# A change to a kernel

A Trainium2 kernel in Tile. Each change is traced through the code before it is run; then its result is given, and at the end why.

## The kernel

This version passes the check below. Lines that stand in the diff are not repeated here, as marked.

~~~python
from contextlib import ExitStack
import concourse.bass as bass
import concourse.tile as tile
from concourse import mybir
from concourse.bass import ts
from concourse.masks import make_identity
from concourse._compat import with_exitstack
F32 = mybir.dt.float32
BF16 = mybir.dt.bfloat16
I32 = mybir.dt.int32
I8 = mybir.dt.int8
AF = mybir.ActivationFunctionType
ALU = mybir.AluOpType
AX = mybir.AxisListType
PSUM = bass.MemoryType.PSUM
DRAM = bass.MemoryType.DRAM
P = 128
CLIP = 10.0
EPS = 1e-5
SLOPE = 0.2
FAR = -(2.0**127)
ABOVE, NONE = 64.0, -128.0
@with_exitstack
def tile_adj_attention__then__gat(
# ... lines 25 to 38 stand in the diff
    W: bass.AP,
    a: bass.AP,
    out: bass.AP,
):
    nc = tc.nc
    B, N, F = x.shape
    H, D = 4, 64
    CHUNK = 256
    KC = F // P
    NT = N // P
    IB = 512
# ... lines 50 to 62 stand in the diff
    nc.vector.tensor_copy(ident_h, ident)
    ones = const.tile([P, P], F32, name="ones")
# ... lines 65 to 220 stand in the diff
                            kT[h * D : (h + 1) * D, hp, ts(c, P)],
                            qT[h * D : (h + 1) * D, hp, :],
# ... lines 223 to 378 stand in the diff
        )
    args.append(nc.dram_tensor("out_0_dram", arrays["in_x_dram"].shape, F32, kind="ExternalOutput").ap())
    with tile.TileContext(nc) as tc:
        tile_adj_attention__then__gat(tc, *args)
    r = _run(nc, [arrays], core_ids=[0])
    return r.results[0]["out_0_dram"]
~~~

## The check

Each version is built for the chip and then run in the instruction-level simulator with its race detector on. The run must end, and the outputs must be finite and agree with the reference within bounds. A version can fail by a data race, a semaphore race, a deadlock, NaN or inf, wrong values, a read of memory that it has not written, or a refusal by the build. The simulator fills memory that was never written with NaN and refuses most reads of bytes that still belong to an earlier tile. Tile gives a tile its slot at its first write; tiles of one tag take their slots in the order in which the code first writes them, while other ready work may be reordered; a deadlock over slots is found when the kernel is built.

## Change 1, to the kernel above

~~~diff
--- before.py
+++ after.py
@@ -25,14 +25,16 @@
     ctx: ExitStack,
     tc: tile.TileContext,
     x: bass.AP,
+    xT: bass.AP,
     adj: bass.AP,
-    Wq: bass.AP,
+    adjT: bass.AP,
+    WqT: bass.AP,
     bq: bass.AP,
-    Wk: bass.AP,
+    WkT: bass.AP,
     bk: bass.AP,
-    Wv: bass.AP,
+    WvT: bass.AP,
     bv: bass.AP,
-    Wo: bass.AP,
+    WoT: bass.AP,
     bo: bass.AP,
     gamma: bass.AP,
     beta: bass.AP,
@@ -50,13 +52,22 @@
     NIB = N // IB
     TPB = IB // P
     NPAIR = H // 2
-    CPT = CHUNK // P
+    NCH = N // CHUNK
     DH = D // 2
+    HT = NT // 2
+    HN = N // 2
     QSCALE = 1.0 / D**0.5
     const = ctx.enter_context(tc.tile_pool(name="const", bufs=1))
     dram = ctx.enter_context(tc.tile_pool(name="dram", bufs=1, space=DRAM))
-    ps_2 = ctx.enter_context(tc.tile_pool(name="ps_2", bufs=3, space=PSUM))
+    dram3 = ctx.enter_context(tc.tile_pool(name="dram3", bufs=3, space=DRAM))
+    ps_s = ctx.enter_context(tc.tile_pool(name="ps_s", bufs=2, space=PSUM))
+    ps_u = ctx.enter_context(tc.tile_pool(name="ps_u", bufs=1, space=PSUM))
     ps_m = ctx.enter_context(tc.tile_pool(name="ps_m", bufs=2, space=PSUM))
+    one = ctx.enter_context(tc.tile_pool(name="one", bufs=1))
+    two = ctx.enter_context(tc.tile_pool(name="two", bufs=2))
+    three = ctx.enter_context(tc.tile_pool(name="three", bufs=3))
+    eight = ctx.enter_context(tc.tile_pool(name="eight", bufs=8))
+    ctx.enter_context(tc.manual_schedule())
     ident = const.tile([P, P], F32, name="ident")
     make_identity(nc, ident)
     ident_h = const.tile([P, P], BF16, name="ident_h")
@@ -65,156 +76,441 @@
     nc.vector.memset(ones, 1.0)
     nhalf = const.tile([P, TPB], F32, name="nhalf")
     nc.vector.memset(nhalf, -0.5)
+    shifts = const.tile([P, 3], F32, name="shifts")
+    nc.vector.memset(shifts[:, 0:1], -CLIP)
+    nc.vector.memset(shifts[:, 1:2], NONE)
+    nc.vector.memset(shifts[:, 2:3], -1.0)
+    def load_w(name, w):
+        t = const.tile([P, KC, F], F32, name=f"WT_{name}")
+        nc.sync.dma_start(out=t, in_=w.rearrange("(k p) o -> p k o", p=P))
+        return t
+    def load_c(name, v):
+        t = const.tile([P, KC], F32, name=name)
+        nc.sync.dma_start(out=t, in_=v.rearrange("(k p) -> p k", p=P))
+        return t
+    def xT_tile(b, ib, name):
+        t = three.tile([P, KC, IB], F32, tag="xT", name=f"xT_{name}{b}_{ib}")
+        nc.sync.dma_start(out=t, in_=xT[b, :, ts(ib, IB)].rearrange("(k p) n -> p k n", p=P))
+        return t
+    WT = {"k": load_w("k", WkT)}
+    first_xT = [xT_tile(0, ib, "k") for ib in range(2)]
+    WT["q"] = load_w("q", WqT)
+    bk_c = load_c("bk_c", bk)
+    bq_c = load_c("bq_c", bq)
+    nc.vector.tensor_scalar_mul(bq_c, bq_c, QSCALE)
+    mask = [dram.tile([NIB, 2, P, HT, IB], I8, name=f"mask{n}") for n in range(2)]
+    far = dram.tile([NT, 2, P, HN], BF16, name="far")
+    def mask_block(n, ib, hf, name):
+        t = two.tile([P, HT, IB], I8, tag=f"mask{n}", name=f"mk{n}_{name}")
+        nc.sync.dma_start(out=t, in_=mask[n][ib, hf])
+        return t
+    def raw_block(ib, hf, pieces):
+        raw = one.tile([P, HT, IB], I32, tag="wh", name=f"raw{ib}_{hf}")
+        w = HT // pieces
+        for i in range(pieces):
+            c0 = hf * HT + i * w
+            nc.sync.dma_start(
+                out=raw[:, ts(i, w), :],
+                in_=adjT[c0 * P : (c0 + w) * P, ts(ib, IB)].rearrange("(c p) q -> p c q", p=P),
+            )
+        return raw
+    def make_mask(n, m, raw, ib, hf, i, w):
+        r = slice(i, i + w)
+        nc.vector.tensor_scalar(m[:, r, :], raw[:, r, :], 0.0, None, (ALU.not_equal, ALU.is_gt)[n])
+        if n == 1:
+            for c in range(i, i + w):
+                t = hf * HT + c - ib * TPB
+                if 0 <= t < TPB:
+                    nc.vector.tensor_max(m[:, c, ts(t, P)], m[:, c, ts(t, P)], ident_h)
+        lo, hi = ((-CLIP, CLIP), (NONE, ABOVE))[n]
+        nc.scalar.activation(m[:, r, :], m[:, r, :], AF.Identity, bias=shifts[:, n : n + 1], scale=hi - lo)
+    def masks_made():
+        raw, m0 = first_raw, first_m0
+        for ib in range(NIB):
+            for hf in range(2):
+                if (ib, hf) != (0, 0):
+                    while beat < HT * (2 * ib + hf - 1):
+                        yield
+                    raw = raw_block(ib, hf, 1)
+                    m0 = two.tile([P, HT, IB], I8, tag="mask0", name=f"mk0_0_{ib}_{hf}")
+                    blocks0[ib, hf] = m0
+                    yield
+                    for i in range(0, HT, 4):
+                        make_mask(0, m0, raw, ib, hf, i, 4)
+                        yield
+                nc.sync.dma_start(out=mask[0][ib, hf], in_=m0)
+                m1 = two.tile([P, HT, IB], I8, tag="mask1", name=f"mb1_{ib}_{hf}")
+                for i in range(0, HT, 4):
+                    make_mask(1, m1, raw, ib, hf, i, 4)
+                    yield
+                nc.sync.dma_start(out=mask[1][ib, hf], in_=m1)
+    def far_made():
+        for it in range(NT):
+            raw = one.tile([P, N], I32, tag="sj_row", name=f"rawf{it}")
+            nc.sync.dma_start(out=raw, in_=adj[ts(it, P), :])
+            yield
+            yield
+            for hf in range(2):
+                fb = two.tile([P, HN], BF16, tag="fb", name=f"mf{it}_{hf}")
+                nc.vector.tensor_scalar(fb, raw[:, ts(hf, HN)], 0.0, None, ALU.is_gt)
+                t = it - hf * HT
+                if 0 <= t < HT:
+                    nc.vector.tensor_max(fb[:, ts(t, P)], fb[:, ts(t, P)], ident_h)
+                nc.vector.tensor_scalar(fb, fb, -1.0, -FAR, ALU.add, ALU.mult)
+                nc.sync.dma_start(out=far[it, hf], in_=fb)
+                yield
+    first_raw = raw_block(0, 0, 4)
+    first_xT.append(xT_tile(0, 2, "k"))
+    WT["v"] = load_w("v", WvT)
+    WT["o"] = load_w("o", WoT)
+    bv_c = load_c("bv_c", bv)
     def row_bc(name, v):
         t = const.tile([P, F], F32, name=name)
         nc.sync.dma_start(out=t, in_=v.partition_broadcast(P))
         return t
-    bv_bc = row_bc("bv_bc", bv)
     bo_bc = row_bc("bo_bc", bo)
     gamma_bc = row_bc("gamma_bc", gamma)
     beta_bc = row_bc("beta_bc", beta)
-    bk_c = const.tile([P, KC], F32, name="bk_c")
-    nc.sync.dma_start(out=bk_c, in_=bk.rearrange("(k p) -> p k", p=P))
-    bq_c = const.tile([P, KC], F32, name="bq_c")
-    nc.sync.dma_start(out=bq_c, in_=bq.rearrange("(k p) -> p k", p=P))
-    nc.vector.tensor_scalar_mul(bq_c, bq_c, QSCALE)
-    mask0 = const.tile([P, NT, N], I8, name="mask0")
-    mask1 = const.tile([P, NT, N], I8, name="mask1")
-    far = dram.tile([NT, P, N], BF16, name="far")
-    WT = {}
     W_aug = const.tile([P, KC, F + 2], F32, name="W_aug")
-    a_rep = {}
-    with tc.tile_pool(name="setup", bufs=2) as setup:
-        for name, w in (("q", Wq), ("k", Wk), ("v", Wv), ("o", Wo)):
-            wn = setup.tile([P, KC, F], F32, tag="wn", name=f"wn_{name}")
-            if name == "o":
-                by_half = w.rearrange("(o p) (h k m) -> p o k h m", p=P, h=H, k=2)
-                for o in range(KC):
-                    for k in range(2):
-                        nc.sync.dma_start(
-                            out=wn[:, o, ts(k, P)].rearrange("p (h m) -> p h m", h=H), in_=by_half[:, o, k]
+    nc.sync.dma_start(out=W_aug[:, :, 0:F], in_=W.rearrange("(k p) o -> p k o", p=P))
+    a_bc = []
+    for n in range(2):
+        t = one.tile([P, F], F32, tag=("hx", "ex")[n], name=f"a_bc{n}")
+        nc.sync.dma_start(out=t, in_=a[n * F : (n + 1) * F, :].rearrange("f o -> (f o)").partition_broadcast(P))
+        a_bc.append(t)
+    def weights_made():
+        for n in range(2):
+            for k in range(KC):
+                wa = one.tile([P, F], F32, tag="hr", name=f"wa{n}_{k}")
+                nc.vector.tensor_mul(wa, W_aug[:, k, 0:F], a_bc[n])
+                nc.vector.reduce_sum(W_aug[:, k, F + n : F + n + 1], wa, axis=AX.X)
+            yield
+        pb = ps_m.tile([P, F], F32, tag="m", name="pb")
+        for k in range(KC):
+            rep = one.tile([P, P], F32, tag="hr", name=f"bvr{k}")
+            nc.vector.tensor_scalar(rep, ones, bv_c[:, k : k + 1], None, ALU.mult)
+            nc.tensor.matmul(pb, rep, WT["o"][:, k, :], start=(k == 0), stop=(k == KC - 1))
+        nc.vector.scalar_tensor_tensor(bo_bc, pb, float(NCH), bo_bc, ALU.mult, ALU.add)
+    def proj_T(dst, name, xt, bias, scale, tag):
+        for o in range(NPAIR):
+            pm = ps_m.tile([P, IB], F32, tag="m", name=f"p{tag}_{o}")
+            for k in range(KC):
+                nc.tensor.matmul(pm, WT[name][:, k, ts(o, P)], xt[:, k, :], start=(k == 0), stop=(k == KC - 1))
+            nc.scalar.activation(dst[:, o, :], pm, AF.Identity, bias=bias[:, o : o + 1], scale=scale)
+    def make_kT(b, tiles):
+        kT = one.tile([P, NPAIR, N], F32, tag="kT", name=f"kT{b}")
+        for ib in range(NIB):
+            proj_T(kT[:, :, ts(ib, IB)], "k", tiles[ib], bk_c, 1.0, f"k{b}_{ib}")
+            if len(tiles) < NIB:
+                tiles.append(xT_tile(b, len(tiles), "k"))
+        return kT
+    def make_v(b, tiles):
+        v = one.tile([P, NT, F], F32, tag="v", name=f"v{b}")
+        for ib in range(NIB):
+            for t2 in range(TPB // 2):
+                pv = ps_m.tile([P, 2, F], F32, tag="m", name=f"pv{b}_{ib}_{t2}")
+                for j in range(2):
+                    for k in range(KC):
+                        nc.tensor.matmul(
+                            pv[:, j, :],
+                            tiles[ib][:, k, ts(2 * t2 + j, P)],
+                            WT["v"][:, k, :],
+                            start=(k == 0),
+                            stop=(k == KC - 1),
                         )
-            else:
-                nc.sync.dma_start(out=wn, in_=w.rearrange("(o p) i -> p o i", p=P))
-            pt = ps_m.tile([P, KC, F], F32, tag="m", name=f"pw_{name}")
-            for k in range(KC):
-                for o in range(KC):
-                    nc.tensor.transpose(pt[:, k, ts(o, P)], wn[:, o, ts(k, P)], ident)
-            WT[name] = const.tile([P, KC, F], F32, name=f"WT_{name}")
-            nc.vector.tensor_copy(WT[name], pt)
-        nc.sync.dma_start(out=W_aug[:, :, 0:F], in_=W.rearrange("(k p) o -> p k o", p=P))
-        for n in range(2):
-            a_bc = setup.tile([P, F], F32, tag="a_bc", name=f"a_bc{n}")
-            nc.sync.dma_start(
-                out=a_bc, in_=a[n * F : (n + 1) * F, :].rearrange("f o -> (f o)").partition_broadcast(P)
-            )
-            for k in range(KC):
-                wa = setup.tile([P, F], F32, tag="wa", name=f"wa{n}_{k}")
-                nc.vector.tensor_mul(wa, W_aug[:, k, 0:F], a_bc)
-                nc.vector.reduce_sum(W_aug[:, k, F + n : F + n + 1], wa, axis=AX.X)
-        for name, n, s in (("i", 0, 1.0), ("i2", 0, SLOPE), ("j", 1, 1.0)):
-            a_rep[name] = const.tile([P, KC, P], F32, name=f"a_rep_{name}")
-            for k in range(KC):
-                nc.vector.tensor_scalar(
-                    a_rep[name][:, k, :], ones, W_aug[:, k, F + n : F + n + 1], s, ALU.mult, ALU.mult
-                )
-        for it in range(NT):
-            araw = setup.tile([P, N], I32, tag="araw", name=f"araw{it}")
-            nc.sync.dma_start(out=araw, in_=adj[ts(it, P), :])
-            e0 = setup.tile([P, N], BF16, tag="e0", name=f"e0_{it}")
-            nc.vector.tensor_scalar(e0, araw, 0.0, None, ALU.not_equal)
-            e1 = setup.tile([P, N], BF16, tag="e1", name=f"e1_{it}")
-            nc.vector.tensor_scalar(e1, araw, 0.0, None, ALU.is_gt)
-            nc.vector.tensor_max(e1[:, ts(it, P)], e1[:, ts(it, P)], ident_h)
-            fb = setup.tile([P, N], BF16, tag="fb", name=f"fb{it}")
-            nc.vector.tensor_scalar(fb, e1, -1.0, -FAR, ALU.add, ALU.mult)
-            nc.sync.dma_start(out=far[it], in_=fb)
-            for g in range(2):
-                half = NT // 2
-                for e, m, hi, lo in ((e0, mask0, CLIP, -CLIP), (e1, mask1, ABOVE, NONE)):
-                    pt = ps_m.tile([P, half, P], BF16, tag="m", name=f"pm{it}_{g}")
-                    for c in range(half):
-                        nc.tensor.transpose(pt[:, c, :], e[:, ts(g * half + c, P)], ident_h)
-                    to = m[:, ts(g, half), ts(it, P)]
-                    nc.vector.tensor_scalar(to, pt, hi - lo, lo, ALU.mult, ALU.add)
-    big = ctx.enter_context(tc.tile_pool(name="big", bufs=1))
-    xp = ctx.enter_context(tc.tile_pool(name="xp", bufs=5))
-    wp = ctx.enter_context(tc.tile_pool(name="wp", bufs=2))
-    rp = ctx.enter_context(tc.tile_pool(name="rp", bufs=1))
-    ep = ctx.enter_context(tc.tile_pool(name="ep", bufs=4))
-    sp = ctx.enter_context(tc.tile_pool(name="sp", bufs=3))
+                nc.scalar.copy(v[:, ib * TPB + 2 * t2 : ib * TPB + 2 * t2 + 2, :], pv)
+            if len(tiles) < NIB:
+                tiles.append(xT_tile(b, len(tiles), "v"))
+        return v
+    def make_qT(b, ib, xt):
+        qT = one.tile([P, NPAIR, IB], F32, tag="qT", name=f"qT{b}_{ib}")
+        proj_T(qT, "q", xt, bq_c, QSCALE, f"q{b}_{ib}")
+        return qT
     def stats(src, name):
-        st = sp.tile([P, TPB, 6], F32, tag="st", name=f"st_{name}")
-        mv = sp.tile([P, TPB, 2], F32, tag="mv", name=f"mv_{name}")
+        st = two.tile([P, TPB, 6], F32, tag="st", name=f"st_{name}")
+        mv = two.tile([P, TPB, 2], F32, tag="mv", name=f"mv_{name}")
         for t in range(TPB):
             nc.vector.bn_stats(st[:, t, :], src[:, t, :])
             nc.vector.bn_aggr(mv[:, t, :], st[:, t, :])
-        rstd = sp.tile([P, TPB], F32, tag="rstd", name=f"rstd_{name}")
+        rstd = two.tile([P, TPB], F32, tag="rstd", name=f"rstd_{name}")
         nc.vector.tensor_scalar_add(rstd, mv[:, :, 1], EPS)
         nc.gpsimd.tensor_tensor(rstd, rstd, nhalf, ALU.pow)
         return mv, rstd
-    def normalize(dst, src, name):
-        mv, rstd = stats(src, name)
+    def normalize(dst, mv, rstd):
         for t in range(TPB):
             nc.vector.tensor_scalar(
-                dst[:, t, :], src[:, t, :], mv[:, t, 0:1], rstd[:, t : t + 1], ALU.subtract, ALU.mult
+                dst[:, t, :], dst[:, t, :], mv[:, t, 0:1], rstd[:, t : t + 1], ALU.subtract, ALU.mult
             )
-    def transposed(xs, name):
-        xT = big.tile([P, KC, N], F32, tag="xT", name=name)
-        for ib in range(NIB):
-            for k in range(KC):
-                pt = ps_m.tile([P, TPB, P], F32, tag="m", name=f"p_{name}_{ib}_{k}")
-                for t in range(TPB):
-                    nc.tensor.transpose(pt[:, t, :], xs[ib][:, t, ts(k, P)], ident)
-                nc.scalar.copy(xT[:, k, ts(ib, IB)], pt.rearrange("p t c -> p (t c)"))
-        return xT
     def bc_rows(v):
         return v.unsqueeze(1).to_broadcast([P, TPB, F])
-    for b in range(B):
-        xs = []
-        for ib in range(NIB):
-            xt = xp.tile([P, TPB, F], F32, tag="x", name=f"x{b}_{ib}")
-            nc.sync.dma_start(out=xt, in_=x[b, ts(ib, IB), :].rearrange("(t p) f -> p t f", p=P))
-            xs.append(xt)
-        xT = transposed(xs, f"xT{b}")
-        kT = big.tile([P, NPAIR, N], F32, tag="kT", name=f"kT{b}")
-        for ib in range(NIB):
-            for o in range(NPAIR):
-                pk = ps_m.tile([P, IB], F32, tag="m", name=f"pk{b}_{ib}_{o}")
-                for k in range(KC):
-                    nc.tensor.matmul(
-                        pk, WT["k"][:, k, ts(o, P)], xT[:, k, ts(ib, IB)], start=(k == 0), stop=(k == KC - 1)
-                    )
-                nc.scalar.activation(kT[:, o, ts(ib, IB)], pk, AF.Identity, bias=bk_c[:, o : o + 1])
-        v = big.tile([P, NT, F + 1], F32, tag="v", name=f"v{b}")
-        for c2 in range(NT // 2):
-            pv = ps_m.tile([P, 2, F], F32, tag="m", name=f"pv{b}_{c2}")
+    h_d = dram.tile([B, NIB, P, TPB, F], F32, name="h_d")
+    hT_d = dram.tile([B, NIB, P, KC, IB], F32, name="hT_d")
+    fin_done = [0] * B
+    fins = []
+    def fin(b, ib, ctxT):
+        xt = one.tile([P, TPB, F], F32, tag="x", name=f"x{b}_{ib}")
+        nc.sync.dma_start(out=xt, in_=x[b, ts(ib, IB), :].rearrange("(t p) f -> p t f", p=P))
+        yield
+        y = one.tile([P, TPB, F], F32, tag="y", name=f"y{b}_{ib}")
+        nc.gpsimd.tensor_add(y, xt, bc_rows(bo_bc))
+        nc.gpsimd.tensor_add(xt, xt, bc_rows(beta_bc))
+        for t2 in range(TPB // 2):
+            po = ps_m.tile([P, 2, F], F32, tag="m", name=f"po{b}_{ib}_{t2}")
             for j in range(2):
                 for k in range(KC):
                     nc.tensor.matmul(
-                        pv[:, j, :],
-                        xT[:, k, ts(2 * c2 + j, P)],
-                        WT["v"][:, k, :],
+                        po[:, j, :],
+                        ctxT[:, k, ts(2 * t2 + j, P)],
+                        WT["o"][:, k, :],
                         start=(k == 0),
                         stop=(k == KC - 1),
                     )
-            nc.vector.tensor_add(
-                v[:, ts(c2, 2), 0:F], pv, bv_bc.unsqueeze(1).to_broadcast([P, 2, F])
+            nc.vector.tensor_add(y[:, ts(t2, 2), :], po, y[:, ts(t2, 2), :])
+        mv, rstd = stats(y, f"a{b}_{ib}")
+        yield
+        normalize(y, mv, rstd)
+        nc.gpsimd.tensor_mul(y, y, bc_rows(gamma_bc))
+        nc.gpsimd.tensor_add(y, y, xt)
+        yield
+        mv, rstd = stats(y, f"b{b}_{ib}")
+        yield
+        normalize(y, mv, rstd)
+        nc.sync.dma_start(out=h_d[b, ib], in_=y)
+        yield
+        hT = three.tile([P, KC, IB], F32, tag="xT", name=f"hT{b}_{ib}")
+        for k in range(KC):
+            pt = ps_m.tile([P, TPB, P], F32, tag="m", name=f"pt{b}_{ib}_{k}")
+            for t in range(TPB):
+                nc.tensor.transpose(pt[:, t, :], y[:, t, ts(k, P)], ident)
+            nc.scalar.copy(hT[:, k, :], pt.rearrange("p t c -> p (t c)"))
+        nc.sync.dma_start(out=hT_d[b, ib], in_=hT)
+        fin_done[b] += 1
+    def maxima(b, ib, st):
+        mx = two.tile([P, TPB], F32, tag="mx", name=f"mx{b}_{ib}")
+        m2 = two.tile([P, 2, TPB], F32, tag="m2", name=f"m2{b}_{ib}")
+        fbs = []
+        def fb_load(n):
+            t, hf = n // 2, n % 2
+            fb = two.tile([P, HN], BF16, tag="fb", name=f"fb{b}_{ib}_{n}")
+            nc.sync.dma_start(out=fb, in_=far[ib * TPB + t, hf])
+            fbs.append(fb)
+        fb_load(0)
+        fb_load(1)
+        yield
+        yield
+        for t in range(TPB):
+            for hf in range(2):
+                fb = fbs[2 * t + hf]
+                nc.vector.tensor_tensor_reduce(
+                    out=fb,
+                    in0=st["sj_row"][:, ts(hf, HN)],
+                    in1=fb,
+                    scale=1.0,
+                    scalar=2 * FAR * 0.999,
+                    op0=ALU.add,
+                    op1=ALU.max,
+                    accum_out=m2[:, hf, t : t + 1],
+                )
+                if 2 * t + hf + 2 < 2 * TPB:
+                    fb_load(2 * t + hf + 2)
+            yield
+        s_i = st["sij"][:, ts(ib, TPB), 0]
+        nc.vector.tensor_max(mx, m2[:, 0, :], m2[:, 1, :])
+        nc.vector.tensor_add(mx, mx, s_i)
+        nc.vector.scalar_tensor_tensor(mx, mx, SLOPE, mx, ALU.mult, ALU.max)
+        nc.vector.tensor_sub(m2[:, 0, :], s_i, mx)
+        nc.vector.scalar_tensor_tensor(m2[:, 1, :], s_i, SLOPE, mx, ALU.mult, ALU.subtract)
+        pt = ps_m.tile([2 * TPB, P], F32, tag="m", name=f"pab{b}_{ib}")
+        nc.tensor.transpose(pt, m2.rearrange("p n t -> p (n t)"), ident)
+        rows = two.tile([2 * TPB, P], F32, tag="rows", name=f"abr{b}_{ib}")
+        nc.scalar.copy(rows, pt)
+        ab_d = dram3.tile([2 * TPB, P], F32, tag="ab_d", name=f"ab_d{b}_{ib}")
+        nc.sync.dma_start(out=ab_d, in_=rows)
+        yield
+        ab = two.tile([P, 2, IB], F32, tag="ab", name=f"ab{b}_{ib}")
+        nc.sync.dma_start(
+            out=ab.rearrange("p n q -> p (n q)"),
+            in_=ab_d.rearrange("r c -> (r c)").partition_broadcast(P),
+        )
+        st["ab"][ib] = ab
+        yield
+        yield
+    def fin1(b, ib, hx, acc):
+        hr = one.tile([P, TPB, F], F32, tag="hr", name=f"hr{b}_{ib}")
+        nc.sync.dma_start(out=hr, in_=h_d[b, ib])
+        yield
+        pr = ps_m.tile([P, TPB], F32, tag="m", name=f"pr{b}_{ib}")
+        for t in range(TPB):
+            nc.tensor.matmul(pr[:, t : t + 1], acc[:, ts(t, P)], ones[:, 0:1], start=True, stop=True)
+        r = two.tile([P, TPB], F32, tag="r1", name=f"r1{b}_{ib}")
+        nc.vector.reciprocal(r, pr)
+        for t in range(TPB):
+            nc.vector.tensor_scalar(hx[:, t, :], hx[:, t, :], r[:, t : t + 1], 1.0, ALU.mult, ALU.add)
+        ex = one.tile([P, TPB, F], F32, tag="ex", name=f"ex{b}_{ib}")
+        nc.scalar.activation(ex, hx, AF.Exp, bias=shifts[:, 2:3])
+        yield
+        nc.vector.scalar_tensor_tensor(hx, ex, 1.0, hx, ALU.min, ALU.max)
+        nc.gpsimd.tensor_add(hx, hx, hr)
+        yield
+        mv, rstd = stats(hx, f"c{b}_{ib}")
+        yield
+        normalize(hx, mv, rstd)
+        nc.sync.dma_start(out=out[b, ts(ib, IB), :].rearrange("(t p) f -> p t f", p=P), in_=hx)
+    def product(us, w, wh, c):
+        for t in range(TPB):
+            nc.tensor.matmul(
+                us[:, t, :],
+                w[:, ts(t, P)],
+                wh[:, c, :],
+                start=(c == 0 and t % 2 == 0),
+                stop=(c == NT - 1),
+                skip_group_check=True,
             )
-        for ib in range(NIB):
-            qT = wp.tile([P, NPAIR, IB], F32, tag="q", name=f"qT{b}_{ib}")
-            for o in range(NPAIR):
-                pq = ps_m.tile([P, IB], F32, tag="m", name=f"pq{b}_{ib}_{o}")
-                for k in range(KC):
-                    nc.tensor.matmul(
-                        pq, WT["q"][:, k, ts(o, P)], xT[:, k, ts(ib, IB)], start=(k == 0), stop=(k == KC - 1)
-                    )
-                nc.scalar.activation(qT[:, o, :], pq, AF.Identity, bias=bq_c[:, o : o + 1], scale=QSCALE)
-            ctxT = wp.tile([P, 2, IB], F32, tag="ctx", name=f"ctxT{b}_{ib}")
-            def scores(c):
-                es = []
+    def layer1():
+        late = None
+        for b in range(B):
+            while fin_done[b] < NIB or late:
+                if late:
+                    late()
+                    late = None
+                yield "beat"
+            hts = {}
+            def ht_load(ib):
+                t = three.tile([P, KC, IB], F32, tag="xT", name=f"hTl{b}_{ib}")
+                nc.sync.dma_start(out=t, in_=hT_d[b, ib])
+                hts[ib] = t
+            ht_load(0)
+            yield "beat"
+            wh = one.tile([P, NT, F], F32, tag="wh", name=f"wh{b}")
+            sij = two.tile([P, NT, 2], F32, tag="sij", name=f"sij{b}")
+            for ib in range(NIB):
+                if ib + 1 < NIB:
+                    ht_load(ib + 1)
+                for t in range(TPB):
+                    pw = ps_m.tile([P, F + 2], F32, tag="m", name=f"pw{b}_{ib}_{t}")
+                    for k in range(KC):
+                        nc.tensor.matmul(
+                            pw, hts[ib][:, k, ts(t, P)], W_aug[:, k, :], start=(k == 0), stop=(k == KC - 1)
+                        )
+                    nc.scalar.copy(wh[:, ib * TPB + t, :], pw[:, 0:F])
+                    nc.scalar.copy(sij[:, ib * TPB + t, :], pw[:, F : F + 2])
+                yield "beat"
+            sj = two.tile([P, 2, NT], F32, tag="sj", name=f"sj{b}")
+            nc.vector.tensor_copy(sj[:, 0, :], sij[:, :, 1])
+            nc.vector.tensor_scalar_mul(sj[:, 1, :], sij[:, :, 1], SLOPE)
+            pt = ps_m.tile([NT, P], F32, tag="m", name=f"psj{b}")
+            nc.tensor.transpose(pt, sj[:, 0, :], ident)
+            rows = two.tile([NT, P], F32, tag="rows", name=f"sjr{b}")
+            nc.scalar.copy(rows, pt)
+            sj_d = dram3.tile([NT, P], F32, tag="sj_d", name=f"sj_d{b}")
+            nc.sync.dma_start(out=sj_d, in_=rows)
+            sj_row = one.tile([P, N], F32, tag="sj_row", name=f"sj_row{b}")
+            nc.sync.dma_start(out=sj_row, in_=sj_d.rearrange("r c -> (r c)").partition_broadcast(P))
+            st = {"sij": sij, "sj_row": sj_row, "ab": {}}
+            for _ in maxima(b, 0, st):
+                yield "beat"
+            for ib in range(NIB):
+                nxt = maxima(b, ib + 1, st) if ib + 1 < NIB else iter(())
+                ab = st["ab"][ib]
+                mk = mask_block(1, ib, 0, f"{b}_{ib}_0")
+                mks = [mk, None]
+                us = None
+                acc = None
+                ws = {}
+                for c in range(NT):
+                    if c == 1:
+                        mks[1] = mask_block(1, ib, 1, f"{b}_{ib}_1")
+                    z = two.tile([P, IB], F32, tag="z", name=f"z{b}_{ib}_{c}")
+                    nc.scalar.activation(z, ab[:, 1, :], AF.Identity, bias=sj[:, 1, c : c + 1])
+                    nc.vector.scalar_tensor_tensor(z, ab[:, 0, :], sj[:, 0, c : c + 1], z, ALU.add, ALU.max)
+                    nc.vector.tensor_tensor(z, z, mks[c // HT][:, c % HT, :], ALU.min)
+                    w = three.tile([P, IB], F32, tag="w", name=f"w{b}_{ib}_{c}")
+                    nc.scalar.activation(w, z, AF.Exp)
+                    ws[c] = w
+                    if c == 1:
+                        acc = two.tile([P, IB], F32, tag="acc", name=f"acc{b}_{ib}")
+                        nc.gpsimd.tensor_add(acc, ws[0], ws[1])
+                    elif c:
+                        nc.gpsimd.tensor_add(acc, acc, w)
+                    if late:
+                        late()
+                        late = None
+                    if c:
+                        if c == 1:
+                            us = ps_u.tile([P, TPB, F], F32, tag="us", name=f"us{b}_{ib}")
+                        product(us, ws.pop(c - 1), wh, c - 1)
+                    if c >= 2:
+                        next(nxt, None)
+                    yield "step"
+                for _ in nxt:
+                    yield "beat"
+                def late(b=b, ib=ib, us=us, acc=acc, w=ws.pop(NT - 1), wh=wh):
+                    product(us, w, wh, NT - 1)
+                    hx = one.tile([P, TPB, F], F32, tag="hx", name=f"hx{b}_{ib}")
+                    nc.scalar.copy(hx, us)
+                    fins.append(fin1(b, ib, hx, acc))
+        if late:
+            late()
+    l1 = layer1()
+    l1_live = True
+    agenda = {}
+    beat = 0
+    credit = 0.0
+    RATE = 1.25
+    def at(when, fn):
+        agenda.setdefault(when, []).append(fn)
+    def side(steps):
+        nonlocal l1_live, credit
+        credit = min(credit + steps, 2.0)
+        while l1_live:
+            what = next(l1, None)
+            if what is None:
+                l1_live = False
+            elif what == "step":
+                credit -= 1.0
+                if credit >= 1.0:
+                    continue
+            break
+        for fn in agenda.pop(beat, []):
+            fn()
+        for g in list(fins):
+            if next(g, g) is g:
+                fins.remove(g)
+    first_m0 = two.tile([P, HT, IB], I8, tag="mask0", name="mk0_0_0_0")
+    blocks0 = {(0, 0): first_m0}
+    kT = make_kT(0, first_xT)
+    for i in range(0, HT, 2):
+        make_mask(0, first_m0, first_raw, 0, 0, i, 2)
+    qT = make_qT(0, 0, xT_tile(0, 0, "q"))
+    fins.append(weights_made())
+    fins.append(masks_made())
+    fins.append(far_made())
+    prev = None
+    v = None
+    total = B * NIB * NCH
+    mk0 = {}
+    for J in range(total + 1):
+        b, ib, j = J // (NIB * NCH), J // NCH % NIB, J % NCH
+        live = J < total
+        if live and j == 0:
+            ctxT = one.tile([P, 2, IB], F32, tag="ctx", name=f"ctxT{b}_{ib}")
+        cur = {"b": b, "ib": ib, "j": j, "es": [], "ctxT": ctxT, "v": None, "name": f"{b}_{ib}_{j}"}
+        for half in range(2):
+            c = 2 * j + half
+            if live:
+                if c % HT == 0:
+                    if b == 0:
+                        mk = blocks0[ib, c // HT]
+                    else:
+                        mk = mk0.pop((b, ib, c // HT))
+                if c % HT == 1:
+                    n = (b * NIB + ib) * 2 + c // HT + 1
+                    nb, nib, nhf = n // (2 * NIB), n // 2 % NIB, n % 2
+                    if 0 < nb < B:
+                        mk0[nb, nib, nhf] = mask_block(0, nib, nhf, f"{nb}_{nib}_{nhf}")
+                scs = []
                 for hp in range(NPAIR):
-                    sc = ps_2.tile([P, 2, IB], F32, tag="two", name=f"sc{b}_{ib}_{hp}_{c}")
+                    sc = ps_s.tile([P, 2, IB], F32, tag="sc", name=f"sc{b}_{ib}_{c}_{hp}")
                     for h in range(2):
                         nc.tensor.matmul(
                             sc[:, h, :],
@@ -223,156 +519,111 @@
                             start=True,
                             stop=True,
                         )
-                    cap = mask0[:, c, ts(ib, IB)].unsqueeze(1).to_broadcast([P, 2, IB])
-                    nc.vector.scalar_tensor_tensor(sc, sc, -CLIP, cap, ALU.max, ALU.min)
-                    e = ep.tile([P, 2, IB], F32, tag="e", name=f"e{b}_{ib}_{hp}_{c}")
-                    nc.scalar.activation(e, sc, AF.Exp)
-                    es.append(e)
-                return es
-            ud = {}
-            def values(c, es):
-                j, first, last = c // CPT, c % CPT == 0, c % CPT == CPT - 1
-                if first:
-                    ud["u"] = ps_2.tile([P, 2, IB], F32, tag="two", name=f"u{b}_{ib}_{j}")
-                    ud["d"] = ps_m.tile([P, IB], F32, tag="m", name=f"d{b}_{ib}_{j}")
-                u, d = ud["u"], ud["d"]
-                for part in range(3):
-                    for h in range(H):
-                        rows = slice(h * DH, (h + 1) * DH)
-                        f0 = h * D + part * DH
-                        nc.tensor.matmul(
-                            u[rows, part, :] if part < 2 else d[rows, :],
-                            v[:, c, f0 : f0 + DH] if part < 2 else ones[:, 0:DH],
-                            es[h // 2][:, h % 2, :],
-                            start=first,
-                            stop=last,
+                    scs.append(sc)
+                cap = mk[:, c % HT, :].unsqueeze(1).to_broadcast([P, 2, IB])
+                for hp in range(NPAIR):
+                    nc.vector.scalar_tensor_tensor(scs[hp], scs[hp], -CLIP, cap, ALU.max, ALU.min)
+                for hp in range(NPAIR):
+                    e = eight.tile([P, 2, IB], F32, tag="e", name=f"e{b}_{ib}_{c}_{hp}")
+                    nc.scalar.activation(e, scs[hp], AF.Exp)
+                    cur["es"].append(e)
+            if prev is not None:
+                if half == 0:
+                    prev["un"] = three.tile([P, 2, IB], F32, tag="un", name=f"un{prev['name']}")
+                for part in ((0,), (1, 2))[half]:
+                    m = ps_m.tile([P, IB], F32, tag="m", name=f"u{prev['name']}_{part}")
+                    for i in range(2):
+                        pc = 2 * prev["j"] + i
+                        for h in range(H):
+                            f0 = h * D + part * DH
+                            nc.tensor.matmul(
+                                m[h * DH : (h + 1) * DH, :],
+                                prev["v"][:, pc, f0 : f0 + DH] if part < 2 else ones[:, 0:DH],
+                                prev["es"][2 * i + h // 2][:, h % 2, :],
+                                start=(i == 0),
+                                stop=(i == 1),
+                            )
+                    if part < 2:
+                        nc.scalar.copy(prev["un"][:, part, :], m)
+                    else:
+                        ds = two.tile([P, IB], F32, tag="ds", name=f"ds{prev['name']}")
+                        nc.scalar.copy(ds, m)
+                        dc = two.tile([P, IB // DH], F32, tag="dc", name=f"dc{prev['name']}")
+                        nc.sync.dma_start(
+                            out=dc, in_=ds.rearrange("(h m) (n w) -> h m n w", m=DH, n=DH)[:, 0, :, :]
                         )
-                if last:
-                    r = rp.tile([P, IB], F32, tag="r", name=f"r{b}_{ib}_{j}")
-                    nc.vector.reciprocal(r, d)
-                    r2 = r.unsqueeze(1).to_broadcast([P, 2, IB])
-                    if j == 0:
-                        nc.vector.tensor_mul(ctxT, u, r2)
-                    else:
-                        un = wp.tile([P, 2, IB], F32, tag="un", name=f"un{b}_{ib}_{j}")
-                        nc.vector.tensor_mul(un, u, r2)
-                        nc.gpsimd.tensor_add(ctxT, ctxT, un)
-            pending = []
-            for c in range(NT):
-                pending.append((c, scores(c)))
-                if len(pending) > 1:
-                    values(*pending.pop(0))
-            for args in pending:
-                values(*args)
-            y = wp.tile([P, TPB, F], F32, tag="y", name=f"y{b}_{ib}")
-            for t2 in range(TPB // 2):
-                po = ps_m.tile([P, 2, F], F32, tag="m", name=f"po{b}_{ib}_{t2}")
-                for j in range(2):
-                    for k in range(KC):
-                        nc.tensor.matmul(
-                            po[:, j, :],
-                            ctxT[:, k, ts(2 * t2 + j, P)],
-                            WT["o"][:, k, :],
-                            start=(k == 0),
-                            stop=(k == KC - 1),
-                        )
-                nc.vector.tensor_add(y[:, ts(t2, 2), :], po, xs[ib][:, ts(t2, 2), :])
-            nc.gpsimd.tensor_add(y, y, bc_rows(bo_bc))
-            normalize(y, y, f"a{b}_{ib}")
-            nc.gpsimd.tensor_mul(y, y, bc_rows(gamma_bc))
-            nc.gpsimd.tensor_add(y, y, bc_rows(beta_bc))
-            nc.gpsimd.tensor_add(y, y, xs[ib])
-            normalize(xs[ib], y, f"b{b}_{ib}")
-        xT = transposed(xs, f"hT{b}")
-        wh = big.tile([P, NT, F + 1], F32, tag="v", name=f"wh{b}")
-        nc.vector.memset(wh[:, :, F : F + 1], 1.0)
-        sij = sp.tile([P, NT, 2], F32, tag="sij", name=f"sij{b}")
-        for t in range(NT):
-            pw = ps_m.tile([P, F + 2], F32, tag="m", name=f"pwh{b}_{t}")
-            for k in range(KC):
-                nc.tensor.matmul(pw, xT[:, k, ts(t, P)], W_aug[:, k, :], start=(k == 0), stop=(k == KC - 1))
-            nc.vector.tensor_copy(sij[:, t, :], pw[:, F : F + 2])
-            nc.vector.tensor_copy(wh[:, t, 0:F], pw[:, 0:F])
-        sj2 = sp.tile([P, NT], F32, tag="sj2", name=f"sj2{b}")
-        nc.vector.tensor_scalar_mul(sj2, sij[:, :, 1], SLOPE)
-        sj_row = big.tile([P, N], F32, tag="kT", name=f"sj_row{b}")
-        for ib in range(NIB):
-            pj = ps_m.tile([P, IB], F32, tag="m", name=f"pj{b}_{ib}")
-            for k in range(KC):
-                nc.tensor.matmul(
-                    pj, a_rep["j"][:, k, :], xT[:, k, ts(ib, IB)], start=(k == 0), stop=(k == KC - 1)
-                )
-            nc.scalar.copy(sj_row[:, ts(ib, IB)], pj)
-        for ib in range(NIB):
-            mx = sp.tile([P, TPB], F32, tag="mx", name=f"mx{b}_{ib}")
-            for t in range(TPB):
-                fb = wp.tile([P, N], BF16, tag="ctx", name=f"fb{b}_{ib}_{t}")
-                nc.sync.dma_start(out=fb, in_=far[ib * TPB + t])
-                nc.vector.tensor_tensor_reduce(
-                    out=fb,
-                    in0=sj_row,
-                    in1=fb,
-                    scale=1.0,
-                    scalar=2 * FAR * 0.999,
-                    op0=ALU.add,
-                    op1=ALU.max,
-                    accum_out=mx[:, t : t + 1],
-                )
-            nc.vector.tensor_add(mx, mx, sij[:, ts(ib, TPB), 0])
-            nc.vector.scalar_tensor_tensor(mx, mx, SLOPE, mx, ALU.mult, ALU.max)
-            dg = wp.tile([P, TPB, P], F32, tag="un", name=f"dg{b}_{ib}")
-            for t in range(TPB):
-                nc.vector.tensor_scalar(dg[:, t, :], ident, mx[:, t : t + 1], -1.0, ALU.mult, ALU.mult)
-            ab = wp.tile([P, 2, IB], F32, tag="q", name=f"ab{b}_{ib}")
-            for n, name in enumerate(("i", "i2")):
-                pa = ps_m.tile([P, IB], F32, tag="m", name=f"pa{b}_{ib}_{n}")
-                for k in range(KC):
-                    nc.tensor.matmul(
-                        pa, a_rep[name][:, k, :], xT[:, k, ts(ib, IB)], start=(k == 0), stop=False
-                    )
-                nc.tensor.matmul(pa, ones, dg.rearrange("p t c -> p (t c)"), start=False, stop=True)
-                nc.scalar.copy(ab[:, n, :], pa)
-            us = [ps_2.tile([P, 2, IB], F32, tag="two", name=f"us{b}_{ib}_{n}") for n in range(TPB // 2)]
-            for c in range(NT):
-                e = ep.tile([P, 2, IB], F32, tag="e", name=f"g{b}_{ib}_{c}")
-                w, z = e[:, 0, :], e[:, 1, :]
-                nc.scalar.activation(z, ab[:, 1, :], AF.Identity, bias=sj2[:, c : c + 1])
-                nc.vector.scalar_tensor_tensor(z, ab[:, 0, :], sij[:, c, 1:2], z, ALU.add, ALU.max)
-                nc.vector.tensor_tensor(z, z, mask1[:, c, ts(ib, IB)], ALU.min)
-                nc.scalar.activation(w, z, AF.Exp)
-                for t in range(TPB):
-                    nc.tensor.matmul(
-                        us[t // 2][:, t % 2, 0 : F + 1],
-                        w[:, ts(t, P)],
-                        wh[:, c, :],
-                        start=(c == 0),
-                        stop=(c == NT - 1),
-                    )
-            hx = wp.tile([P, TPB, F], F32, tag="y", name=f"hx{b}_{ib}")
-            r = sp.tile([P, TPB], F32, tag="rd", name=f"rd{b}_{ib}")
-            ex = ep.tile([P, TPB, F], F32, tag="e", name=f"ex{b}_{ib}")
-            for t in range(TPB):
-                u = us[t // 2][:, t % 2, :]
-                nc.vector.reciprocal(r[:, t : t + 1], u[:, F : F + 1])
-                nc.vector.tensor_scalar(hx[:, t, :], u[:, 0:F], r[:, t : t + 1], None, ALU.mult)
-            nc.vector.tensor_scalar_min(ex, hx, 0.0)
-            nc.scalar.activation(ex, ex, AF.Exp)
-            nc.vector.scalar_tensor_tensor(hx, ex, -1.0, hx, ALU.add, ALU.max)
-            nc.gpsimd.tensor_add(hx, hx, xs[ib])
-            normalize(hx, hx, f"c{b}_{ib}")
-            nc.sync.dma_start(out=out[b, ts(ib, IB), :].rearrange("(t p) f -> p t f", p=P), in_=hx)
-_INS = [
-    "x", "adj", "L0_gnn_Wq", "L0_gnn_bq", "L0_gnn_Wk", "L0_gnn_bk", "L0_gnn_Wv", "L0_gnn_bv",
-    "L0_gnn_Wo", "L0_gnn_bo", "L0_gnn_gamma", "L0_gnn_beta", "L1_gnn_W", "L1_gnn_a",
-]
+                        prev["dc"] = dc
+                        def inverse(p=prev):
+                            nc.vector.reciprocal(p["dc"], p["dc"])
+                            p["rd"] = dram3.tile([H, IB], F32, tag="rd", name=f"rd{p['name']}")
+                            nc.sync.dma_start(out=p["rd"].rearrange("h (m w) -> (h m) w", m=DH), in_=p["dc"])
+                        def spread(p=prev):
+                            p["r"] = two.tile([P, IB], F32, tag="r", name=f"r{p['name']}")
+                            nc.sync.dma_start(out=p["r"], in_=p["rd"].unsqueeze(1).to_broadcast([H, DH, IB]))
+                        def scaled(p=prev):
+                            r2 = p["r"].unsqueeze(1).to_broadcast([P, 2, IB])
+                            if p["j"] == 0:
+                                nc.vector.tensor_mul(p["ctxT"], p["un"], r2)
+                            else:
+                                nc.vector.tensor_mul(p["un"], p["un"], r2)
+                                nc.gpsimd.tensor_add(p["ctxT"], p["ctxT"], p["un"])
+                            if p["j"] == NCH - 1:
+                                fins.append(fin(p["b"], p["ib"], p["ctxT"]))
+                        at(beat + 1, inverse)
+                        at(beat + 2, spread)
+                        at(beat + 3, scaled)
+            side(RATE)
+            if half == 1:
+                if live and j == NCH - 2 and J + 2 < total:
+                    nb, nib = (b, ib + 1) if ib + 1 < NIB else (b + 1, 0)
+                    xq = xT_tile(nb, nib, "q")
+                if live and j == NCH - 1 and J + 1 < total:
+                    if nb != b:
+                        tiles = [xT_tile(nb, i, "k") for i in range(2)]
+                    qT = make_qT(nb, nib, xq)
+                    if nb != b:
+                        kT = make_kT(nb, tiles)
+                        tiles_v = [xT_tile(nb, i, "v") for i in range(3)]
+                if live and J % (NIB * NCH) == 0:
+                    if b == 0:
+                        tiles_v = [xT_tile(0, i, "v") for i in range(3)]
+                    v = make_v(b, tiles_v)
+                if live:
+                    cur["v"] = v
+            beat += 1
+        prev = cur if live else None
+    while agenda or fins or l1_live:
+        side(3.0)
+        beat += 1
 def kernel(**inputs):
     import numpy as _np
     import concourse.bacc as _bacc
     from concourse.bass_utils import run_bass_kernel_spmd as _run
     nc = _bacc.Bacc("TRN2", target_bir_lowering=False, num_devices=1)
+    i = {k.replace("L0_gnn_", "").replace("L1_gnn_", ""): _np.asarray(v) for k, v in inputs.items()}
+    def halves(v):
+        return v.reshape(4, 2, 32, -1).transpose(1, 0, 2, 3).reshape(v.shape)
+    laid = {
+        "x": i["x"],
+        "xT": i["x"].transpose(0, 2, 1),
+        "adj": i["adj"],
+        "adjT": i["adj"].T,
+        "WqT": i["Wq"].T,
+        "bq": i["bq"],
+        "WkT": i["Wk"].T,
+        "bk": i["bk"],
+        "WvT": i["Wv"].T,
+        "bv": halves(i["bv"]),
+        "WoT": halves(i["Wo"].T),
+        "bo": i["bo"],
+        "gamma": i["gamma"],
+        "beta": i["beta"],
+        "W": i["W"],
+        "a": i["a"],
+    }
     arrays, args = {}, []
-    for name in _INS:
-        v = _np.ascontiguousarray(inputs[name])
+    for name, v in laid.items():
+        v = _np.ascontiguousarray(v)
         arrays[f"in_{name}_dram"] = v
         args.append(
             nc.dram_tensor(f"in_{name}_dram", v.shape, mybir.dt.from_np(v.dtype), kind="ExternalInput").ap()
~~~

### Trace

1. Hunks in order.
 - Signature: adds `xT`, `adjT` and pre-transposed weights.
 - Constants and pools: `NCH`, `HT`, `HN`; pools `ps_s`, `ps_u`, `ps_m`, `one`, `two`, `three`, `eight`, `dram3`; `tc.manual_schedule()`.
 - Setup: masks move to DRAM as half blocks, made by the generators `masks_made` and `far_made`; `weights_made` folds bv into `bo_bc`.
 - Layer 0: main loop over J with a deferred `agenda` and `fin`.
 - Layer 1: generator `layer1` with `maxima`, `late` and `fin1`.
 - Host: `halves` permutes bv and Wo.

2. PSUM. With IB=512, `sc` [P,2,512] F32 is 4 KiB, 2 banks, times 2 bufs = 4. `us` [P,4,256] is 2 banks. `m` is 1 bank times 2. The total is 8 banks, exactly full.

3. SBUF in bytes. The shapes are not printed; F=H*D=256. `first_xT` reaches ib=2, so NIB is at least 3; N=2048 is taken (NIB=4, NT=16, HT=8).
 - const: 512+256+512+32+32, weights 8192, three columns 96, three rows 3072, `W_aug` 2080: 14784.
 - one: wh, kT, v 49152; sj_row 8192; hx, ex, hr, qT, x, y, ctx 28672: 86016.
 - two: masks 16384, fb 4096, ab 8192, z/acc/ds/r 16384, rows 1024, small tags 1152: 47232.
 - three: xT 12288, w 6144, un 12288: 30720. eight: 32768.
 - The sum is 211520. The Trainium skill's SBUF page gives about 208 KiB usable, so it fits by about 1,300.

4. Slot cycles under program order: does any tile's first write precede, in code, the last read of the tile it replaces? Tag `xT`, 3 slots, at the start: k0, k1, k2 are loaded; `proj_T` reads k0 before k3 is appended. Then q is read at once, and three v tiles load at beat 1, with v3 appended after v0 is read. No cycle.

5. Tag `xT` later. `xq` loads after the side call of beat 13 and is read after beat 15; the same pair recurs at 29/31, 45/47, 61/63. At beat 63 `xq`, k0, k1 are live (3), `make_qT` reads xq, `make_kT` consumes the k tiles, then three v tiles stay live until `make_v` after beat 65. Would a `fin` allocate `hT` at 64 or 65? `fin(0,0)`: prev J=7 is handled at beat 17, `scaled` at 20, and five yields put `hT` at 25. The others fall at 41, 57, 73. Layer 1 of b=0 sees `fin_done[0] == NIB` only at 74 and loads at 74 to 77; `xq` comes after 77, when only ht3 is live. Neither falls in the 64 to 65 window.

6. Tag `ctx`, one slot. `ctxT` of ib=1 is first written by `scaled` of J=8, at beat 22. The old one is read by `po` in the second step of `fin`, beat 21. One beat of margin, in the right order.

7. Tag `e`, 8 slots. Each J makes 4; those of J-1 are read by parts 0, 1 and 2 during J. The first `e` of J+1 comes after them. `un` of k is last read at beat 2k+6; its slot returns at 2k+8.

8. Tag `mask0`, 2 slots. Block n is gated by `while beat < HT * (2 * ib + hf - 1)`, so from beat 8(n-1); block n-2 has its last read at 8(n-1)-1. Block n is finished in code about 3 beats later, needed at 8n. For b=1, n=8 loads at c=9 of the previous block row, beat 57, into block 6's slot, last read at 55. The key (1,0,0) is the one popped.

9. Shared one-slot tags. `wh`: raw blocks end near beat 53, `wh0` starts at 75. `sj_row`: `far_made` takes 4 beats for each of 16 rows, ending near 64; `sj_row0` comes near 79. `hx`/`ex`: the a_bc reads end in the first beats. In the drain, `side(3.0)` gives 2 steps, so 16 steps take about 8 calls against 5 for `fin1`; `hx` is free before the next `late()`.

10. `us`, one slot: `late()` does the last product and `nc.scalar.copy(hx, us)` at c=0, and the new `us` is first written at c=1. Across batches, `while fin_done[b] < NIB or late` drains it before `wh` is rewritten. The `w` slots are never more than 3 live.

11. PSUM flags. `start=(c == 0 and t % 2 == 0)` with two t per bank: the even t clears the bank, and the odd t finds clear bits and overwrites. That is the PSUM page's first idiom for groups sharing a bank in disjoint columns. In `m`, each head has its own quadrant, so its `start=(i == 0)` clears only its own bits. `pr` uses single closed matmuls, whose data survives a later clear.

12. Values. Mask: 0/1 becomes 20m-10 or 192m-128, giving 64 and -128, inside I8. `adjT` rows are keys, and the diagonal index `t` matches. bv: each of 8 chunks has weights summing to 1, so 8·bv·Wo is right, and `halves` permutes bv and Wo like `ctxT`'s (part, h, m). ELU: max(min(exp(u),1),u+1) equals elu+1; the constant leaves in the layer norm. `acc` covers c=0 through 15.

13. Does `nb` survive from j=6 to j=7? The mask code rewrites it only at c=1 and 9; j=7 has c=14, 15. It survives. `v`: at J=32 both halves read `prev["v"]`, the old tile, before `make_v` writes.

14. New DMAs: `dc` [128,16] from `ds` viewed [4,32,16], and `r` [128,512] from [4,32,512]. Element counts agree (2048 and 65536), and the strided SBUF side steps partitions only in dim 0, as the DMA page asks. Whether the builder takes unequal ranks the Trainium skill does not say; nothing printed refutes it. The data is right: dc[(h,n),w] is ds[32h,16n+w], returned through `rd`.

15. Weighing: no certain fault was met. The riskiest new access is the `ctxT` rewrite at beat 22 against the `po` read, closed by `at(beat + 3, scaled)` and the second `fin` step at 21; next are the tight SBUF sum and the unequal DMA ranks. The forecast is a pass.

Verdict before the run: it passes the check (chance of passing: 75 in 100).

### Result

The version passed the check. It also gave the right result on a Trainium2 chip.

## Why change 1 passed

A near version deadlocked:

~~~text
DeadlockException: Deadlock detected!
Tile mk0_0_1_1_721 (needed by I-761, InstTensorScalarPtr from kernel.py::119) is waiting for a slot of tag 'mask0' of pool 'two' (bufs=2); all of that tag's slots are held by mk0_0_0_1_338, mk0_0_1_0_530.
Tile sc0_0_15_0_800 (needed by I-801, InstMatmult from kernel.py::508) is waiting for a slot of tag 'sc' of pool 'ps_s' (bufs=2); all of that tag's slots are held by sc0_0_14_0_765, sc0_0_14_1_768.
If the tiles on a line above must be live at the same time, raise bufs= for their tag or give some of them another tag.
  line 625, in kernel: with tile.TileContext(nc) as tc:
~~~

From that version to this one:

~~~diff
--- before.py
+++ after.py
@@ -130,4 +130,6 @@
             for hf in range(2):
                 if (ib, hf) != (0, 0):
+                    while beat < HT * (2 * ib + hf - 1):
+                        yield
                     raw = raw_block(ib, hf, 1)
                     m0 = two.tile([P, HT, IB], I8, tag="mask0", name=f"mk0_0_{ib}_{hf}")
@@ -358,5 +360,10 @@
         for t in range(TPB):
             nc.tensor.matmul(
-                us[:, t, :], w[:, ts(t, P)], wh[:, c, :], start=(c == 0 and t % 2 == 0), stop=(c == NT - 1)
+                us[:, t, :],
+                w[:, ts(t, P)],
+                wh[:, c, :],
+                start=(c == 0 and t % 2 == 0),
+                stop=(c == NT - 1),
+                skip_group_check=True,
             )
     def layer1():
~~~

The spot that decides is tag `mask0`: two slots in `two`, shared by the block being scored and the next one built by `masks_made`. The generator advances once per beat. Ungated, the first block takes two yields and each later one five, so block (1,0) is first written at beat 8, just after the last read of (0,0) at beat 7. Block (1,1) is first written at beat 13, but (0,1) is read for c=8 to 15, through beat 15.

The near message shows exactly this: I-761 waits for `mk0_0_1_1` while `mk0_0_0_1` and `mk0_0_1_0` hold both slots. Under `manual_schedule` that write stands on VectorE ahead of the clamp of `sc0_0_14`, so both `sc` slots stay held and `sc0_0_15` waits too. The clamps that would free `mk0_0_0_1` lie behind the stuck write (VectorE is a strict FIFO on the PSUM page).

The line `while beat < HT * (2 * ib + hf - 1)` holds block n until beat 8(n-1); block n-2 is last read at 8(n-1)-1. For (1,1) the gate opens at 16, first write at 17. From n=2 on a block is complete at 8(n-1)+2, in time for beat 8n. The diff's other hunk, `skip_group_check=True` in `product`, touches neither tag that the message names. Deciding rule, from the code and the message: a slot is not reused before its last read, so where `manual_schedule` fixes the order of the engine that does both, that read must precede the slot's new first write in program order.

The trace in hindsight. Step 8 decided it: it read the gate, set 8(n-1) against block n-2's last read at 8(n-1)-1, and checked the reload at beat 57 against 55. The last step ranked the `ctxT` rewrite as riskiest, though the near run failed on `mask0`. Step 3 took N=2048 without printed shapes; the near message's `sc0_0_15` and `mk0_0_1_1` fit it. The pass settles two doubts: the builder accepts the unequal-rank DMAs, and the allocation fits. The trace did not work out what happens without the gate; the ungated collision at beat 13 was computable from the yields.

To carry over. Where a generator builds blocks ahead into a pool with few slots under a manual schedule, count its yields against the consumer's beats and check that each block's first write follows, in program order, the last read of the block whose slot it takes.
